# Cross-attention followed by a top-2 mixture-of-experts feed-forward layer

A Trainium2 kernel in raw Bass, and a series of changes to it. Each change is traced through the code, then its result is given.

Each engine runs its own program inside one `nc.Block`, and semaphores alone order them. The `turns` loop computes attention for 16 blocks of 128 tokens, and `pool` scatters normalised rows into the DRAM tensor `x_rows`, grouped by expert. The `tile_turns` loop then runs `NT` = 40 expert tiles: `sp` loads a tile into one of 8 `xg` slots, PE transposes and multiplies, `act` and DVE form the gated hidden layer, and the weighted result goes into one of 16 `yt` slots. `pool` scatters tiles 0 to 37 from `yt` into `y_rows`, adding 16 to `st_y[s]` with s = k % 16, and those counts guard reuse of the `yt` and `ids` slots. The last two tiles are placed by PE products with `chosen_rows`, and `sp` loads `ys` for the final sums once every `st_y` has its full count.

## The inputs

The reference program's inputs, by name, type and shape:

~~~text
x: float32 [16, 128, 128]
ctx_2048: float32 [16, 128, 256]
mask_BxS2_fk1: float32 [16, 128]
g_xattn: float32 [1]
g_ffn: float32 [1]
L0_xattn_W_src: float32 [256, 256]
L0_xattn_b_src: float32 [256]
L0_xattn_W_tgt: float32 [128, 128]
L0_xattn_b_tgt: float32 [128]
L0_xattn_W_out: float32 [128, 256]
L0_xattn_b_out: float32 [128]
L0_ffn_w1: float32 [8, 352, 128]
L0_ffn_w2: float32 [8, 128, 352]
L0_ffn_w3: float32 [8, 352, 128]
L0_ffn_new_w1: float32 [1, 352, 128]
L0_ffn_new_w2: float32 [1, 128, 352]
L0_ffn_new_w3: float32 [1, 352, 128]
L0_ffn_gate_weight: float32 [8, 128]
L0_ffn_new_gate_weight: float32 [1, 128]
L0_ffn_gate_bias: float32 [1]
~~~

## The kernel

This version passes the check below. Parts that the changes do not touch are left out, as marked.

~~~python
from contextlib import ExitStack
import concourse.bass as bass
from concourse import mybir
ALU = mybir.AluOpType
ACT = mybir.ActivationFunctionType
AX = mybir.AxisListType
F32 = mybir.dt.float32
BF16 = mybir.dt.bfloat16
I32 = mybir.dt.int32
F32R = mybir.dt.float32r
P = 128
NB = 16
D = 128
FC = 2
H, HD = 8, 16
HP = 32
UN = 4
NG = NB // UN
GT = UN * P
NE, HID = 9, 352
CH = [0, 128, 224]
NC = len(CH)
KH_POOL, KH_DVE = 1, 2
HH, RH = H // 2, P // 2
NT = 2 * NB + NE - 1
TR, YR = 8, 16
PARTS = [slice(0, 4), slice(4, 8), slice(8, 12), slice(12, 14), slice(14, 16)]
RW = D + 2
SUMMED, BY_PE = 2, (1, 2, 3)
C_ID, C_WEIGHT = D, D + 1
CAP = NB * P + P
EARLY = (TR, TR)
TILES = EARLY + (NT - sum(EARLY),)
PACK, SHIFT = TR // 2, NE
NOWHERE = 1 << 20
SCALE = HD ** -0.5
MASKED = -1.0e30
LN_EPS = 1e-5
TOP_EPS = 1e-20
KNEE = 8.0
FLOOR = -88.72
STRETCH = 1024.0
SWITCH = 3
FIRST = {"ident": P, "head_rows": HH, "gates": 2, "b_key": 1, "b_qry": 1, "b_val": D}
CONSTS = {"mask_t": NB, "b_res": D, "rows_below": P, "experts": NE, "first_rows": NE, "first_ids": 2 * UN, "nowhere": 1, "gate_b": NE, "rows_of": P, "blocks": NB}
ROW_CONSTS = {"first_tiles": NE, "experts_upto": NE * NE, "tiles": NT, "digits": NT}
ROUNDER = 1.5 * 2.0 ** 23
NCTX, WARM = 3, 24
def build(nc, x, ctxT, mask, first, consts, row_consts, w_srcT, w_tgtT, w_outT, w13T, w2T, gateT, x_rows, y_rows, out):
    with ExitStack() as ctx:
        def sb(name, shape, dt=F32):
            return ctx.enter_context(nc.sbuf_tensor(name, shape, dt))
        def ps(name, shape):
            return ctx.enter_context(nc.psum_tensor(name, shape, F32))
        def sem(name):
            return ctx.enter_context(nc.semaphore(name))
# ... lines 57 to 63 left out
        ident, head_rows = part["ident"], part["head_rows"]
        gates, tgates = part["gates"], sb("tgates", [P, 2])
        w_src = sb("w_src", [P, FC, 2 * D])
        w_tgt = sb("w_tgt", [P, D])
        w_out, w_outg = sb("w_out", [P, 2, D]), sb("w_outg", [P, 2, D])
        b_key, b_qry, b_val = part["b_key"], part["b_qry"], part["b_val"]
        b_res, b_resg, mask_t = part["b_res"], sb("b_resg", [P, D]), part["mask_t"]
        bias_b = sb("bias_b", [P, NB * P], BF16)
        share = sb("share", [P, P], BF16)
        minus_half, minus_one, spare = sb("minus_half", [P, UN]), sb("minus_one", [P, UN]), sb("spare", [P, 3 * D], BF16)
        xs = sb("xs", [P, NB, D])
        st1, mv1 = sb("st1", [P, NB, 6]), sb("mv1", [P, NB, 2])
        ve1, rs1 = sb("ve1", [P, NB]), sb("rs1", [P, NB])
        less1, off1 = sb("less1", [P, NB]), sb("off1", [P, NB])
        qT = sb("qT", [P, (NB + 1) * P])
        vals, factors = sb("vals", [P, NB, H, HD + 1]), sb("factors", [P, NB, HD + 1])
        v_cur = sb("v_cur", [P, UN, H, HP])
        less, probs = sb("less", [P, 2, H]), sb("probs", [P, 2, H, P])
        probsT = sb("probsT", [P, 2, H, P])
# ... lines 83 to 86 left out
        GZ = UN * NE
# ... lines 88 to 98 left out
        stage = sb("stage", [P, 2, 2, UN, RW])
        in_tiles, tile_count, tiles_of = sb("in_tiles", [1, NE]), sb("tile_count", [1, NE]), sb("tiles_of", [1, NE])
        upto, end, jump = sb("upto", [1, NE, NE]), sb("end", [1, NE]), sb("jump", [1, NE])
        reach, step_of, used = sb("reach", [1, NE + 1]), sb("step_of", [1, NE]), sb("used", [1, NE + 1])
        jumped, row_f, row_of = sb("jumped", [1, NT, NE]), sb("row_f", [1, NT]), sb("row_of", [1, NT], I32)
        passed, expert_f = sb("passed", [1, NT, NE]), sb("expert_f", [1, NT])
        digits, packed_f = sb("digits", [1, NT]), sb("packed_f", [1, NT // PACK])
        experts_packed = sb("experts_packed", [1, NT // PACK + 1], I32)
        pads = sb("pads", [P, NE, RW])
        ids_in = sb("ids_in", [P, YR], I32)
        xg, xg_high, xg_low, ids, zero = sb("xg", [P, TR, RW]), sb("xg_high", [P, 2, P], F32R), sb("xg_low", [P, 2, P], F32R), sb("ids", [P, YR], I32), sb("zero", [P, 1], I32)
        flat = [t[:].rearrange("p a h t -> p (a h t)") for t in (probs, probsT)]
        gated, hid = (flat[0][:, i * 2 * HID:(i + 1) * 2 * HID].rearrange("p (r h) -> p r h", r=2) for i in range(2))
        hidT = flat[1][:, 0:2 * NC * P].rearrange("p (r c t) -> p r c t", r=2, c=NC)
        yt = vals[:].rearrange("p b h d -> p (b h d)")[:, 0:YR * D].rearrange("p (r d) -> p r d", r=YR)
        kheads = sb("kheads", [P, HH, NB * P])
        ys = kheads[:].rearrange("p h t -> p (h t)")[:, 0:2 * NB * D].rearrange("p (b c d) -> p b c d", b=NB, c=2)
        chosen_rows = kheads[:].rearrange("p h t -> p (h t)")[:, 2 * NB * D:(2 + SUMMED) * NB * P].rearrange("p (s b t) -> p s b t", s=SUMMED, b=NB)
        token, apart = sb("token", [P, SUMMED]), sb("apart", [P, SUMMED, NB])
        w13_high, w13_low = sb("w13_high", [P, NE, 2, HID], F32R), sb("w13_low", [P, NE, 2, HID], F32R)
        with ExitStack() as projections:
            mask_b, ctx_r, xn1, xn1T, kT = (projections.enter_context(nc.sbuf_tensor(n, shape, F32)) for n, shape in (
                ("mask_b", [P, NB * P]), ("ctx_r", [P, NCTX, FC, GT]), ("xn1", [P, 2, UN, D]), ("xn1T", [P, 2, GT]), ("kT", [P, 2, GT])))
        w2 = sb("w2", [P, NE, NC, D])
# ... lines 123 to 129 left out
            "ld_src", "ld_first", "ld_rest", "ld_tgt", "ld_out", "ld_gate", "ld_row"))
        ones_set = sem("ones_set")
        ld_x = [sem(f"ld_x{n}") for n in range(NG)]
        ld_ctx, ld_msk = [sem(f"ld_ctx{n}") for n in range(NG)], [sem(f"ld_msk{n}") for n in range(NG)]
        ld_w2, st_pad = sem("ld_w2"), sem("st_pad")
        ld_w13 = [sem(f"ld_w13_{n}") for n in range(NE // 3)]
        st_rows = [sem(f"st_rows{n}") for n in range(UN)]
        ld_tile = [sem(f"ld_tile{n}") for n in range(TR)]
        st_last = [sem(f"st_last{n}") for n in range(UN)]
        st_y = [sem(f"st_y{n}") for n in range(YR)]
        ld_y = [sem(f"ld_y{n}") for n in range(len(PARTS))]
        x2_stored, x2_back, st_out = sem("x2_stored"), sem("x2_back"), sem("st_out")
        dve_chain, act_chain, pool_set, table_chain = sem("dve_chain"), sem("act_chain"), sem("pool_set"), sem("table_chain")
        scaled_w = sem("scaled_w")
        stats1, var1, rstd1, ln1 = sem("stats1"), sem("var1"), sem("rstd1"), sem("ln1")
        scale1 = sem("scale1")
        xn1_turned, xn1_copied = sem("xn1_turned"), sem("xn1_copied")
        v_mm, k_mm, q_mm, r_mm = sem("v_mm"), sem("k_mm"), sem("q_mm"), sem("r_mm")
        v_done, k_done, q_done, r_done = sem("v_done"), sem("k_done"), sem("q_done"), sem("r_done")
        kh_pool, kh_dve, kh_act, res_done, bias_set = sem("kh_pool"), sem("kh_dve"), sem("kh_act"), sem("res_done"), sem("bias_set")
        v_set, scores, lessened, prob = (sem(n) for n in ("v_set", "scores", "lessened", "prob"))
        pt_a, pt_b, pt_copied, pv, o_copied = sem("pt_a"), sem("pt_b"), sem("pt_copied"), sem("pv"), sem("o_copied")
        o_turned, rdened, normed, ul_turned, ul_copied = (sem(n) for n in ("o_turned", "rdened", "normed", "ul_turned", "ul_copied"))
        o_mm, x2_done, eps_added, var2, rstd2, ln2 = (sem(n) for n in (
            "o_mm", "x2_done", "eps_added", "var2", "rstd2", "ln2"))
        lg_mm, lg_kept, lg_ready, sig_exp, route_chain = (sem(n) for n in (
            "lg_mm", "lg_kept", "lg_ready", "sig_exp", "route_chain"))
        spaced = sem("spaced")
        ids_cast, ids_copied, kept, w_high, w_low = sem("ids_cast"), sem("ids_copied"), sem("kept"), sem("w_high"), sem("w_low")
        pad_set, chosen, ranked, ranks_kept, weighed, label_set, rows_known, table_set = (sem(n) for n in (
            "pad_set", "chosen", "ranked", "ranks_kept", "weighed", "label_set", "rows_known", "table_set"))
        x_turned, x_high, x_low, h1_mm, h3_mm, silu_done, hid_done = (sem(n) for n in (
            "x_turned", "x_high", "x_low", "h1_mm", "h3_mm", "silu_done", "hid_done"))
        hid_turned, hid_copied, y_mm, y_done, y_added = (sem(n) for n in ("hid_turned", "hid_copied", "y_mm", "y_done", "y_added"))
        last_copied, st_zero, token_known, row_chosen, summed, last_out, last_added = sem("last_copied"), sem("st_zero"), sem("token_known"), sem("row_chosen"), sem("summed"), sem("last_out"), sem("last_added")
        block = ctx.enter_context(nc.Block())
        def turns(step):
            for k in range(NB + 1):
                step(k, k % UN, k // UN)
        def routed(k, r, at):
            group, rest = divmod(k - at, UN)
            return group if r == at % UN and 0 <= group < NG else None
        def on(k, lag):
            return 0 <= k - lag < NB
        def after(b, n):
            return b >= n
        def tile_turns(step, between):
            for k in range(NT + 3):
                step(k, k % TR, k // TR)
                between(k)
        def has(k, lag):
            return 0 <= k - lag < NT
        def sum_bank(u):
            return bank[(2, 3, 6, 7)[u]]
        def in_switch(k):
            return k == SWITCH
        def is_last(t):
            return t == NT - 1
        @block.sync
        def _(sp):
            def load_x(n):
                sp.dma_start(xs[:, n * UN:(n + 1) * UN, :], x[:, n * UN:(n + 1) * UN, :]).then_inc(ld_x[n], 16)
            def load_ctx(j):
                cols = slice(j * GT, (j + 1) * GT)
                sp.dma_start(ctx_r[:, j % NCTX, :, :], ctxT[:, :, cols]).then_inc(ld_ctx[j], 16)
            def load_mask(j):
                cols = slice(j * GT, (j + 1) * GT)
                sp.dma_start(mask_b[:, cols], mask[cols].partition_broadcast(P)).then_inc(ld_msk[j], 16)
            def load_w13(n):
                sp.dma_start(w13_low[:, 3 * n:3 * n + 3].bitcast(F32), w13T[3 * n:3 * n + 3].rearrange("e p a b -> p e a b")).then_inc(ld_w13[n], 16)
# ... lines 200 to 219 left out
            sp.dma_start(x_rows[0:NE * CAP].rearrange("(p n r) w -> p n (r w)", p=P, r=NE),
                         pads[:].rearrange("p r w -> p (r w)").unsqueeze(1).to_broadcast([P, CAP // P, NE * RW])).then_inc(st_pad, 16)
            sp.wait_ge(scores, 2 * UN + 1)
            sp.dma_start(w2[:], w2T.rearrange("e p a b -> p e a b")).then_inc(ld_w2, 16)
            sp.dma_start(y_rows.rearrange("(p n) d -> p n d", p=P), pads[:, 0:1, 0:D].to_broadcast([P, 2 * NB, D])).then_inc(st_zero, 16)
            out_tok = out.rearrange("b t d -> (b t) d").rearrange("(p n) d -> p n d", p=P)
            AHEAD = 4
            for n in range(len(EARLY)):
# ... lines 228 to 232 left out
                for p in range(UN):
                    sp.wait_ge(st_rows[p], (NG - len(EARLY) + n) * 32)
                for r in range(TR):
                    if n >= 1:
                        sp.wait_ge(ids_cast, (n - 1) * TR + r + 1)
                        sp.wait_ge(y_done, (n - 1) * TR + r + 1)
                    row = rows[r] if r < AHEAD else sp.value_load(row_of[0:1, n * TR + r:n * TR + r + 1], min_val=0, max_val=NE * CAP)
                    sp.dma_start(xg[:, r, :], x_rows[bass.ds(row, P), :]).then_inc(ld_tile[r], 16)
            sp.wait_ge(rows_known, len(TILES))
            for p in range(UN):
                sp.wait_ge(st_last[p], 32)
            for t in range(sum(EARLY), NT):
                sp.wait_ge(ids_cast, t + 1 - TR)
                sp.wait_ge(y_done, t + 1 - TR)
                row = sp.value_load(row_of[0:1, t:t + 1], min_val=0, max_val=NE * CAP)
                sp.dma_start(xg[:, t % TR, :], x_rows[bass.ds(row, P), :]).then_inc(ld_tile[t % TR], 16)
            sp.wait_ge(x2_stored, 16)
            sp.wait_ge(ln2, NB)
            sp.dma_start(xs[:], out_tok).then_inc(x2_back, 16)
            for place in range(YR):
                sp.wait_ge(st_y[place], len(range(place, NT - SUMMED, YR)) * 16)
            y_tok = y_rows.rearrange("(p n c) d -> p n c d", p=P, c=2)
            sp.wait_ge(x2_back, 16)
            for g, here in enumerate(PARTS):
                sp.dma_start(ys[:, here, :, :], y_tok[:, here, :, :]).then_inc(ld_y[g], 16)
            for g, here in enumerate(PARTS):
                sp.wait_ge(y_added, 2 * g + 2)
                sp.dma_start(out_tok[:, here, :], xs[:, here, :]).then_inc(st_out, 16)
            sp.wait_ge(st_out, 16 * len(PARTS))
        @block.scalar
        def _(act):
# ... lines 264 to 276 left out
            def high(e):
                act.wait_ge(ld_w13[e // 3], 16)
                nc.scalar.copy(w13_high[:, e], w13_low[:, e].bitcast(F32)).then_inc(w_high, 1)
            norm(0)
            def scale_out():
                act.wait_ge(ld_out, 16)
                nc.scalar.activation(tgates[:], gates[:], ACT.Tanh).then_inc(act_chain, 1)
                act.wait_ge(act_chain, 1)
                nc.scalar.activation(w_outg[:], w_out[:], ACT.Copy, scale=tgates[:, 0:1]).then_inc(scaled_w, 1)
            def scale_bias():
                act.wait_ge(ld_rest, 16)
                nc.scalar.activation(b_resg[:], b_res[:], ACT.Copy, scale=tgates[:, 0:1]).then_inc(scaled_w, 1)
            act.wait_ge(ld_first, 16)
            for j in range(NG):
# ... lines 291 to 339 left out
            def sigmoid_exps(g):
                act.wait_ge(lg_ready, g + 1)
                if g >= 1:
                    act.wait_ge(weighed, g)
                nc.scalar.activation(sigs[:], logits[:], ACT.Exp, scale=-1.0).then_inc(sig_exp, 1)
            def turned_back(k):
                act.wait_ge(ul_turned, k - 1)
                if k >= 4:
                    act.wait_ge(o_mm, min(k - 3, NB))
                low, high = 0 if on(k, 2) else 1, 2 if on(k, 3) else 1
                nc.scalar.copy(ulT[:, k % 2, low:high, :], ps_b[:, low * P:high * P].rearrange("p (a t) -> p a t", a=high - low)).then_inc(ul_copied, 1)
# ... lines 351 to 353 left out
            def tile(k, r, i):
                if has(k, 0) and not in_switch(k):
                    act.wait_ge(x_turned, k + 1)
                    if k >= 2:
                        act.wait_ge(h3_mm, k - 1)
                    nc.scalar.copy(xg_high[:, r % 2, :], bank[6][:, 0:P]).then_inc(x_high, 1)
                if has(k, 1):
                    t, q = k - 1, (r - 1) % 2
                    act.wait_ge(h1_mm, t + 1)
                    if t >= 2:
                        act.wait_ge(hid_done, t - 1)
                    nc.scalar.activation(gated[:, q, :], bank[q][:, 0:HID], ACT.Silu).then_inc(silu_done, 1)
                if k == SWITCH - 1:
                    turned_back(NB + 2)
                if has(k, 3) and not in_switch(k):
                    t, place = k - 3, (r - 3) % TR
                    turn = i if r >= 3 else i - 1
                    act.wait_ge(y_mm, t + 1)
                    if t >= YR:
                        act.wait_ge(st_y[t % YR], t // YR * 16)
                    nc.scalar.activation(yt[:, t % YR, :], bank[1 if is_last(t) else 5][:, 0:D], ACT.Copy, scale=xg[:, place, C_WEIGHT:C_WEIGHT + 1]).then_inc(y_done, 1)
                if has(k, 2) and not is_last(k - 2) and not in_switch(k):
                    t, q = k - 2, r % 2
                    act.wait_ge(hid_turned, t + 1)
                    if t >= 2:
                        act.wait_ge(y_mm, t - 1)
                    nc.scalar.copy(hidT[:, q, :, :], bank[4][:, 0:NC * P].rearrange("p (c t) -> p c t", c=NC)).then_inc(hid_copied, 1)
            def between(k):
                if k == SWITCH - 1:
                    nc.scalar.preload_act_table(ACT.Exp)
                    sigmoid_exps(NG - 1)
                    nc.scalar.preload_act_table(ACT.Silu)
            tile_turns(tile, between)
            for u in range(BY_PE[0]):
                act.wait_ge(summed, u + 1)
                nc.scalar.copy(chosen_rows[:, 0, u * UN:(u + 1) * UN, :], sum_bank(u).rearrange("p (b d) -> p b d", b=UN)).then_inc(last_out, 1)
        @block.gpsimd
        def _(pool):
            nc.gpsimd.memset(ones[:], 1.0).then_inc(ones_set, 1)
            nc.gpsimd.memset(minus_half[:], -0.5)
            nc.gpsimd.memset(minus_one[:], -1.0)
            nc.gpsimd.memset(share[:], 1.0 / RH)
            nc.gpsimd.memset(zero[:], 0)
            nc.gpsimd.memset(vals[:, :, :, HD:HD + 1], 1.0)
            nc.gpsimd.memset(pads[:], 0.0).then_inc(pad_set, 1)
            pool.wait_ge(pad_set, 1)
            nc.gpsimd.memset(v_cur[:], 0.0).then_inc(pool_set, 1)
            pool.wait_ge(pool_set, 1)
            def rstd(j):
                here = slice(j * UN, (j + 1) * UN)
                pool.wait_ge(var1, j + 1)
                nc.gpsimd.tensor_tensor(rs1[:, here], ve1[:, here], minus_half[:], ALU.pow).then_inc(scale1, 1)
                nc.gpsimd.tensor_tensor(less1[:, here], mv1[:, here, 0], minus_one[:], ALU.mult).then_inc(scale1, 1)
                pool.wait_ge(scale1, 2 * j + 2)
                nc.gpsimd.tensor_tensor(off1[:, here], less1[:, here], rs1[:, here], ALU.mult).then_inc(rstd1, 1)
            rstd(0)
            pool.wait_ge(ld_first, 16)
            pool.wait_ge(ld_rest, 16)
            nc.gpsimd.tensor_copy(pads[:, :, C_ID], part["nowhere"].to_broadcast([P, NE])).then_inc(pad_set, 1)
            rstd(1)
            pool.wait_ge(scaled_w, 2)
            for j in range(NG):
# ... lines 416 to 423 left out
                here = xs[:, j * UN:(j + 1) * UN, :]
                nc.gpsimd.tensor_tensor(here, here, b_resg[:].unsqueeze(1).to_broadcast([P, UN, D]), ALU.add).then_inc(res_done, 1)
            def step(k, r, i):
                if on(k, 0):
                    if after(k, UN):
                        pool.wait_ge(pv, k - UN + 1)
                    nc.gpsimd.tensor_tensor(v_cur[:, r, :, 0:HD + 1], vals[:, k, :, :], factors[:, k:k + 1, :].to_broadcast([P, H, HD + 1]), ALU.mult).then_inc(v_set, 1)
                if on(k, 3):
                    rstd2_of(k - 3)
# ... lines 433 to 440 left out
            def keep(b):
                par, place = b // UN % 2, b % UN
                pool.wait_ge(ln2, b + 1)
                nc.gpsimd.tensor_copy(stage[:, par, 1, place, 0:D], stage[:, par, 0, place, 0:D]).then_inc(kept, 1)
            def rstd2_of(b):
                q = b % 2
                pool.wait_ge(var2, b + 1)
                nc.gpsimd.tensor_scalar(ve2[:, q:q + 1], mv2[:, q, 1:2], LN_EPS, None, ALU.add).then_inc(eps_added, 1)
                pool.wait_ge(eps_added, b + 1)
                nc.gpsimd.tensor_tensor(rs2[:, q:q + 1], ve2[:, q:q + 1], minus_half[:, 0:1], ALU.pow).then_inc(rstd2, 1)
            spaces = [0]
            def space(n):
                if spaces[0]:
                    pool.wait_ge(spaced, spaces[0])
                nc.gpsimd.memset(spare[:, 0:n], 0.0).then_inc(spaced, 1)
                spaces[0] += 1
                pool.wait_ge(spaced, spaces[0])
            def short_space():
                third = spaces[0] % 3
                if spaces[0] >= 3:
                    pool.wait_ge(spaced, spaces[0] - 2)
                nc.gpsimd.memset(spare[:, third * D:(third + 1) * D], 0.0).then_inc(spaced, 1)
                spaces[0] += 1
            def scatter(g, p, copies=(0, 1)):
                par = g % 2
                pool.wait_ge(label_set, g + 1)
                if g == 0 and p == 0:
                    pool.wait_ge(st_pad, 2 * 16)
                pool.wait_ge(kept, g * UN + p + 1)
                for c in copies:
                    pool.indirect_dma_start(x_rows[:, :], bass.IndirectOffsetOnAxis(ap=slot[:, par, c, p:p + 1], axis=0), stage[:, par, c, p, :], None,
                                            bounds_check=last_slot, oob_is_err=False).then_inc(st_rows[p] if g < NG - 1 else st_last[p], 16)
            pool.wait_ge(v_done, NG + 1)
            pool.wait_ge(q_done, NG + 1)
            pool.wait_ge(bias_set, 2)
            last_slot = pool.to_reg(NE * CAP - 1)
            turns(step)
            last_row = pool.to_reg(2 * NB * P - 1)
            def tile(k, r):
                s = k % YR
                pool.wait_ge(ids_cast, k + 1)
                if k >= YR:
                    pool.wait_ge(st_y[s], k // YR * 16)
                nc.gpsimd.tensor_tensor(ids[:, s:s + 1], ids_in[:, s:s + 1], zero[:], ALU.add).then_inc(ids_copied, 1)
                pool.wait_ge(ids_copied, k + 1)
                if k == 0:
                    pool.wait_ge(st_zero, 16)
                if k < 3 * TR:
                    short_space()
                pool.wait_ge(y_done, k + 1)
                pool.indirect_dma_start(y_rows[:, :], bass.IndirectOffsetOnAxis(ap=ids[:, s:s + 1], axis=0), yt[:, s, :], None,
                                        bounds_check=last_row, oob_is_err=False).then_inc(st_y[s], 16)
            rstd2_of(NB - 2)
            scatter(NG - 2, 0)
            keep(NB - 2)
            rstd2_of(NB - 1)
            scatter(NG - 2, 1)
            scatter(NG - 2, 2)
            keep(NB - 1)
            scatter(NG - 2, 3)
            for k in range(NT - SUMMED):
# ... lines 502 to 506 left out
            for u in range(BY_PE[0]):
                here = slice(u * UN, (u + 1) * UN)
                pool.wait_ge(last_out, u + 1)
                nc.gpsimd.tensor_tensor(xs[:, here, :], xs[:, here, :], chosen_rows[:, 0, here, :], ALU.add).then_inc(last_added, 1)
        @block.vector
        def _(dve):
            links = [0]
            def link(ins):
                links[0] += 1
                ins.then_inc(dve_chain, 1)
                dve.wait_ge(dve_chain, links[0])
# ... lines 518 to 531 left out
            def mask_bias(j):
                cols = slice(j * GT, (j + 1) * GT)
                nc.vector.tensor_scalar(bias_b[:, cols], mask_b[:, cols], 0.0, MASKED, ALU.is_equal, ALU.mult).then_inc(bias_set, 1)
# ... lines 535 to 545 left out
            def low(e):
                dve.wait_ge(w_high, e + 1)
                nc.vector.tensor_tensor(w13_low[:, e], w13_low[:, e].bitcast(F32), w13_high[:, e].bitcast(F32), ALU.subtract).then_inc(w_low, 1)
            def spread(j):
                dve.wait_ge(k_done, j + 2)
                for h in range(KH_POOL, KH_DVE):
                    last = nc.vector.tensor_scalar(kheads[:, h, j * GT:(j + 1) * GT], kT[:, j % 2, :], head_rows[:, h:h + 1], None, ALU.mult)
                last.then_inc(kh_dve, 1)
# ... lines 554 to 581 left out
            LINKS = {"clamp": 1, "keys": 4, "choose": 3, "weigh": 4, "place": 2}
            def route_link(g, stage_name, ins):
                route_links[stage_name] = route_links.get(stage_name, 0) + 1
                before = sum(n for name, n in LINKS.items() if list(LINKS).index(name) < list(LINKS).index(stage_name))
                ins.then_inc(route_chain, 1)
                dve.wait_ge(route_chain, g * sum(LINKS.values()) + before + route_links[stage_name])
# ... lines 588 to 593 left out
            def add_one(g):
                route_links.clear()
                dve.wait_ge(sig_exp, g + 1)
                route_link(g, "keys", nc.vector.tensor_scalar(sigs[:], sigs[:], 1.0, None, ALU.add))
                route_link(g, "keys", nc.vector.reciprocal(sigs[:], sigs[:]))
# ... lines 599 to 604 left out
            def make_keys(g):
                add_one(g)
                above_knee(g)
# ... lines 608 to 623 left out
            def choose(g):
                find_top(g)
                mark_top(g)
            def of_choices(v):
                return v.unsqueeze(1).to_broadcast([P, 2, GZ])
# ... lines 629 to 650 left out
            def label_rows(g):
                nc.vector.tensor_copy(slot[:, g % 2], slot_f[:]).then_inc(label_set, 1)
            def maxima(k, r, half):
                here = slice(half * UN, (half + 1) * UN)
                dve.wait_ge(scores, 2 * k + half + 1)
                nc.vector.tensor_reduce(less[:, r % 2, here], score_ps[:, r % 2, here, :], AX.X, ALU.max, negate=True).then_inc(lessened, 1)
# ... lines 657 to 665 left out
            def norm2(b):
                q, par, place = b % 2, b // UN % 2, b % UN
                dve.wait_ge(rstd2, b + 1)
                if b >= 2 * UN:
                    dve.wait_ge(st_rows[place], (b // UN - 1) * 32)
                nc.vector.scalar_tensor_tensor(stage[:, par, 0, place, 0:D], xs[:, b, :], mv2[:, q, 0:1], rs2[:, q:q + 1].to_broadcast([P, D]),
                                               ALU.subtract, ALU.mult).then_inc(ln2, 1)
            def logits_of(g):
                dve.wait_ge(lg_mm, g * UN + UN)
                nc.vector.tensor_tensor(z[:].rearrange("p (b e) -> p b e", b=UN), ps_b[:, 3 * P:3 * P + GZ].rearrange("p (b e) -> p b e", b=UN),
                                        gate_bb[:].unsqueeze(1).to_broadcast([P, UN, NE]), ALU.add).then_inc(lg_kept, 1)
            def keep_ranks(g):
                dve.wait_ge(ranked, g + 1)
                nc.vector.tensor_tensor(placed[:, g % 2], ps_b[:, 3 * P + GZ:3 * P + 2 * GZ + NE].rearrange("p (b e) -> p b e", e=NE),
                                        placed[:, (g + 1) % 2, UN:UN + 1, :].to_broadcast([P, UN + 1, NE]), ALU.add).then_inc(ranks_kept, 1)
# ... lines 681 to 726 left out
            def table_link(ins):
                table_links[0] += 1
                ins.then_inc(table_chain, 1)
                dve.wait_ge(table_chain, table_links[0])
            def table_span(n):
                return TILES[n], slice(0, TILES[n]), [1, TILES[n], NE]
            def table_counts(n):
                count_tiles(n)
                pass_tiles(n)
# ... lines 736 to 776 left out
            def tokens_of_last():
                for t in range(NT - SUMMED, NT):
                    dve.wait_ge(ld_tile[t % TR], (t // TR + 1) * 16)
                nc.vector.tensor_scalar(token[:], xg[:, TR - SUMMED:TR, C_ID], 0.5, -0.25, ALU.mult, ALU.add).then_inc(token_known, 1)
                dve.wait_ge(token_known, 1)
                nc.vector.tensor_scalar(token[:], token[:], ROUNDER, ROUNDER, ALU.add, ALU.subtract).then_inc(token_known, 1)
                dve.wait_ge(token_known, 2)
                nc.vector.tensor_tensor(apart[:], token[:].unsqueeze(2).to_broadcast([P, SUMMED, NB]), part["blocks"].unsqueeze(1).to_broadcast([P, SUMMED, NB]),
                                        ALU.subtract).then_inc(token_known, 1)
                dve.wait_ge(token_known, 3)
            def choose_rows(u, n):
                here = slice(u * UN, (u + 1) * UN)
                nc.vector.tensor_tensor(chosen_rows[:, n, here], part["rows_of"].unsqueeze(1).to_broadcast([P, UN, P]),
                                        apart[:, n, here].unsqueeze(2).to_broadcast([P, UN, P]), ALU.is_equal).then_inc(row_chosen, 1)
            def cast_ids(t, place, turn):
                dve.wait_ge(ld_tile[place], turn * 16 + 16)
                if t >= YR:
                    dve.wait_ge(ids_copied, t + 1 - YR)
                nc.vector.tensor_copy(ids_in[:, t % YR:t % YR + 1], xg[:, place, C_ID:C_ID + 1]).then_inc(ids_cast, 1)
            def high_in_switch(k, r):
                dve.wait_ge(x_turned, k + 1)
                dve.wait_ge(h3_mm, k - 1)
                nc.vector.tensor_copy(xg_high[:, r % 2, :], bank[6][:, 0:P]).then_inc(x_high, 1)
            def result_in_switch(t):
                dve.wait_ge(y_mm, t + 1)
                nc.vector.tensor_scalar(yt[:, t, :], bank[5][:, 0:D], xg[:, t, C_WEIGHT:C_WEIGHT + 1], None, ALU.mult).then_inc(y_done, 1)
            def turned_in_switch(t):
                dve.wait_ge(hid_turned, t + 1)
                nc.vector.tensor_copy(hidT[:, t % 2, :, :], bank[4][:, 0:NC * P].rearrange("p (c t) -> p c t", c=NC)).then_inc(hid_copied, 1)
            def within(k):
                if k == SWITCH:
# ... lines 808 to 821 left out
            def tile(k, r, i):
                if in_switch(k):
                    high_in_switch(k, r)
                if has(k, 0):
                    dve.wait_ge(x_high, k + 1)
                    if k >= 2:
                        dve.wait_ge(h3_mm, k - 1)
                    nc.vector.tensor_tensor(xg_low[:, r % 2, :], bank[6][:, 0:P], xg_high[:, r % 2, :].bitcast(F32), ALU.subtract).then_inc(x_low, 1)
                within(k)
                if has(k, 1):
                    t, q = k - 1, (r - 1) % 2
                    dve.wait_ge(silu_done, t + 1)
                    dve.wait_ge(h3_mm, t + 1)
                    if t >= 2:
                        dve.wait_ge(hid_turned, t - 1)
                    nc.vector.tensor_tensor(hid[:, q, :], gated[:, q, :], bank[2 + q][:, 0:HID], ALU.mult).then_inc(hid_done, 1)
                if has(k, 3):
                    t, place = k - 3, (r - 3) % TR
                    turn = i if r >= 3 else i - 1
                    if t < NT - SUMMED:
                        cast_ids(t, place, turn)
                if is_last(k - 1):
                    tokens_of_last()
                    dve.wait_ge(hid_turned, NT)
                    dve.wait_ge(y_mm, NT - 2)
                    nc.vector.tensor_copy(hidT[:, (NT - 1) % 2, :, :], bank[0][:, 0:NC * P].rearrange("p (c t) -> p c t", c=NC)).then_inc(last_copied, 1)
            def between(k):
                if k == 0:
# ... lines 850 to 869 left out
            for g, here in enumerate(PARTS):
                u = here.start // UN
                if u in BY_PE:
                    dve.wait_ge(summed, u + 1)
                    base = sum_bank(u)[:, here.start % UN * D:((here.stop - 1) % UN + 1) * D].rearrange("p (b d) -> p b d", d=D)
                else:
                    dve.wait_ge(last_added, u + 1)
                    base = xs[:, here, :]
                dve.wait_ge(ld_y[g], 16)
# ... lines 879 to 883 left out
        def _(pe):
# ... lines 885 to 897 left out
            def keys(j):
                pe.wait_ge(k_done, j + 1)
                for f in range(FC):
                    last = nc.tensor.matmul(bank[1], w_src[:, f, 0:D], ctx_r[:, j % NCTX, f, :], start=(f == 0), stop=(f == FC - 1))
                last.then_inc(k_mm, 1)
# ... lines 903 to 910 left out
            def queries_and_rest(j):
# ... lines 912 to 915 left out
                pe.wait_ge(q_done, j + 1)
                nc.tensor.matmul(bank[2], w_tgt[:], xn1T[:, r, :], start=True, stop=True).then_inc(q_mm, 1)
                pe.wait_ge(scaled_w, 1)
                pe.wait_ge(r_done, j + 1)
# ... lines 920 to 933 left out
            def score_products(k, r, pair, half):
                rows, heads = slice(half * RH, (half + 1) * RH), slice(2 * pair, 2 * pair + 2)
                nc.tensor.matmul(score_ps[:, r % 2, half * HH + 2 * pair:half * HH + 2 * pair + 2, :], qT[rows, k * P:(k + 1) * P],
                                 kheads[rows, heads, k * P:(k + 1) * P], start=(pair == 0), stop=False, tile_position=(half * RH, 0),
                                 skip_group_check=True)
            def score_bias(k, r, half):
                rows = slice(half * RH, (half + 1) * RH)
                nc.tensor.matmul(score_ps[:, r % 2, half * HH:(half + 1) * HH, :], share[rows, :],
                                 bias_b[rows, k * P:(k + 1) * P].unsqueeze(1).to_broadcast([RH, HH, P]),
                                 start=False, stop=True, tile_position=(half * RH, 0), skip_group_check=True).then_inc(scores, 1)
            def step(k, r, i):
                if k == 0:
# ... lines 946 to 996 left out
            def keep_busy(free_bank, times):
                for n in range(times):
                    nc.tensor.matmul(bank[free_bank], ones[:], ones[:].unsqueeze(1).to_broadcast([P, UN, P]), start=True, stop=True)
# ... lines 1000 to 1023 left out
            def gate_and_out(k):
                pe.wait_ge(ul_copied, k - 1)
                if on(k, 3):
                    at = 3 * P + (k - 3) % UN * NE
                    nc.tensor.matmul(ps_b[:, at:at + NE], ulT[:, k % 2, 1, :], gate_w[:], start=True, stop=True).then_inc(lg_mm, 1)
                if on(k, 2):
                    nc.tensor.matmul(ps_b[:, 2 * P:3 * P], ulT[:, k % 2, 0, :], w_outg[:, 1, :], start=True, stop=True).then_inc(o_mm, 1)
            pe.wait_ge(v_done, NG + 1)
            pe.wait_ge(k_done, NG + 1)
# ... lines 1033 to 1045 left out
            def unpack_next(i, n):
                if i * TR + n * PACK < NT:
                    pe.reg_load(late if n % 2 else early, experts_packed[0:1, bass.ds(i * 2 + n, 1)])
            def expert_of(t):
                if t not in unpacked:
                    pack = pe.snap(early if t % TR < PACK else late, min_val=0, max_val=SHIFT ** PACK - 1)
                    unpacked[t] = pe.snap(pack // SHIFT ** (t % PACK) % SHIFT)
                return unpacked[t]
            def hidden(dst, q, e, a):
                def of(w):
                    return w[:, bass.ds(e, 1), a, :].rearrange("p o h -> p (o h)")
# ... lines 1057 to 1060 left out
            def tile(k, r, i):
                if has(k, 0):
                    pe.wait_ge(ld_tile[r], i * 16 + 16)
                    if k >= 1:
                        pe.wait_ge(x_low, k)
                    nc.tensor.transpose(bank[6][:, 0:P], xg[:, r, 0:D], ident).then_inc(x_turned, 1)
                if in_switch(k):
                    gate_and_out(NB + 2)
                if has(k, 1):
                    t, q = k - 1, (r - 1) % 2
                    e = expert_of(k - 1)
                    pe.wait_ge(x_low, t + 1)
                    if t >= 2:
                        pe.wait_ge(hid_done, t - 1)
                    hidden(bank[q], q, e, 0).then_inc(h1_mm, 1)
                    hidden(bank[2 + q], q, e, 1).then_inc(h3_mm, 1)
                if has(k, 0):
                    if r % PACK == PACK - 1:
                        if r == TR - 1 and i < len(EARLY):
                            pe.wait_ge(table_set, i + 2)
                        unpack_next(i, r // PACK + 1)
                    expert_of(k)
                if k == SWITCH - 1:
                    turn_rows(NB + 2)
                if has(k, 3):
                    t3, q3 = k - 3, (r - 3) % 2
                    e3 = expert_of(k - 3)
                    into = bank[5]
                    if is_last(t3):
                        pe.wait_ge(last_copied, 1)
                        into = bank[1]
                    else:
                        pe.wait_ge(hid_copied, t3 + 1)
                        if t3 >= 1:
                            pe.wait_ge(y_done, t3)
                    for c in range(NC):
                        last = nc.tensor.matmul(into[:, 0:D], hidT[:, q3, c, :], w2[:, bass.ds(e3, 1), c, :].rearrange("p o d -> p (o d)"),
                                                start=(c == 0), stop=(c == NC - 1))
                    last.then_inc(y_mm, 1)
                if has(k, 2) and not is_last(k - 2):
                    t2, q2 = k - 2, r % 2
                    pe.wait_ge(hid_done, t2 + 1)
                    if t2 >= 1:
                        pe.wait_ge(hid_copied, t2)
                    for c, c0 in enumerate(CH):
                        last = nc.tensor.transpose(bank[4][:, c * P:(c + 1) * P], hid[:, q2, c0:c0 + P], ident)
                    last.then_inc(hid_turned, 1)
                if is_last(k - 1):
                    pe.wait_ge(hid_done, NT)
                    for c, c0 in enumerate(CH):
                        last = nc.tensor.transpose(bank[0][:, c * P:(c + 1) * P], hid[:, (NT - 1) % 2, c0:c0 + P], ident)
                    last.then_inc(hid_turned, 1)
            def between(k):
                if k == 0:
                    gate_and_out(NB + 1)
                if k == 5:
                    rank(NG - 1)
            tile_turns(tile, between)
            pe.wait_ge(ranks_kept, NG)
            pe.wait_ge(hid_done, NT)
            pe.wait_ge(y_done, NT)
            for u in range(NB // UN):
                if u == BY_PE[0]:
                    pe.wait_ge(x2_back, 16)
                pe.wait_ge(row_chosen, SUMMED * (u + 1))
                for b in range(UN):
                    here = sum_bank(u)[:, b * D:(b + 1) * D]
                    if u in BY_PE:
                        nc.tensor.matmul(here, ident, xs[:, u * UN + b, :], start=True, stop=False)
                    for n in range(SUMMED):
                        last = nc.tensor.matmul(here, chosen_rows[:, n, u * UN + b, :], yt[:, (NT - SUMMED + n) % YR, :], start=(n == 0 and u not in BY_PE), stop=(n == SUMMED - 1))
                last.then_inc(summed, 1)
def kernel(x, ctx_2048, mask_BxS2_fk1, g_xattn, g_ffn, L0_xattn_W_src, L0_xattn_b_src, L0_xattn_W_tgt, L0_xattn_b_tgt,
           L0_xattn_W_out, L0_xattn_b_out, L0_ffn_w1, L0_ffn_w2, L0_ffn_w3, L0_ffn_new_w1, L0_ffn_new_w2, L0_ffn_new_w3,
           L0_ffn_gate_weight, L0_ffn_new_gate_weight, L0_ffn_gate_bias):
    import numpy as np
    import concourse.bacc as bacc
    from concourse.bass_utils import run_bass_kernel_spmd
    def split(a):
        return a.reshape(-1, P, a.shape[1]).transpose(1, 0, 2)
# ... lines 1141 to 1146 left out
    parts = {
# ... lines 1148 to 1165 left out
        "digits": np.tile(float(SHIFT) ** np.arange(PACK), NT // PACK),
# ... lines 1167 to 1187 left out
    args = [nc.dram_tensor(k, v.shape, mybir.dt.from_np(v.dtype), kind="ExternalInput").ap() for k, v in arrays.items()]
    out = nc.dram_tensor("out_0", (NB, P, D), F32, kind="ExternalOutput").ap()
    x_rows = nc.dram_tensor("x_rows", (NE * CAP + P, RW), F32).ap()
    y_rows = nc.dram_tensor("y_rows", (2 * NB * P, D), F32).ap()
# ... lines 1192 to 1195 left out
~~~

## The check

Each version is built for the chip and then run in the instruction-level simulator with its race detector on. The run must end, and the outputs must be finite and agree with the reference within bounds. A version can fail by a data race (a PSUM bank conflict among them), a semaphore race, a deadlock, NaN or inf, wrong values, a read of memory that it has not written, or a refusal by the build. The simulator fills memory that was never written with NaN and refuses most reads of bytes that still belong to an earlier tile.

## Change 1, to the kernel above

~~~diff
--- before.py
+++ after.py
@@ -136,7 +136,7 @@
         st_rows = [sem(f"st_rows{n}") for n in range(UN)]
         ld_tile = [sem(f"ld_tile{n}") for n in range(TR)]
         st_last = [sem(f"st_last{n}") for n in range(UN)]
-        st_y = [sem(f"st_y{n}") for n in range(YR)]
+        st_y = [sem(f"st_y{n}") for n in range(TR)]
         ld_y = [sem(f"ld_y{n}") for n in range(len(PARTS))]
         x2_stored, x2_back, st_out = sem("x2_stored"), sem("x2_back"), sem("st_out")
         dve_chain, act_chain, pool_set, table_chain = sem("dve_chain"), sem("act_chain"), sem("pool_set"), sem("table_chain")
@@ -249,8 +249,8 @@
             sp.wait_ge(x2_stored, 16)
             sp.wait_ge(ln2, NB)
             sp.dma_start(xs[:], out_tok).then_inc(x2_back, 16)
-            for place in range(YR):
-                sp.wait_ge(st_y[place], len(range(place, NT - SUMMED, YR)) * 16)
+            for r in range(TR):
+                sp.wait_ge(st_y[r], (NT // TR - (1 if r >= TR - SUMMED else 0)) * 16)
             y_tok = y_rows.rearrange("(p n c) d -> p n c d", p=P, c=2)
             sp.wait_ge(x2_back, 16)
             for g, here in enumerate(PARTS):
@@ -370,7 +370,7 @@
                     turn = i if r >= 3 else i - 1
                     act.wait_ge(y_mm, t + 1)
                     if t >= YR:
-                        act.wait_ge(st_y[t % YR], t // YR * 16)
+                        act.wait_ge(st_y[place], (turn + 1 - YR // TR) * 16)
                     nc.scalar.activation(yt[:, t % YR, :], bank[1 if is_last(t) else 5][:, 0:D], ACT.Copy, scale=xg[:, place, C_WEIGHT:C_WEIGHT + 1]).then_inc(y_done, 1)
                 if has(k, 2) and not is_last(k - 2) and not in_switch(k):
                     t, q = k - 2, r % 2
@@ -468,6 +468,8 @@
                     pool.wait_ge(st_pad, 2 * 16)
                 pool.wait_ge(kept, g * UN + p + 1)
                 for c in copies:
+                    if g >= NG - 2:
+                        space(3 * D)
                     pool.indirect_dma_start(x_rows[:, :], bass.IndirectOffsetOnAxis(ap=slot[:, par, c, p:p + 1], axis=0), stage[:, par, c, p, :], None,
                                             bounds_check=last_slot, oob_is_err=False).then_inc(st_rows[p] if g < NG - 1 else st_last[p], 16)
             pool.wait_ge(v_done, NG + 1)
@@ -480,7 +482,7 @@
                 s = k % YR
                 pool.wait_ge(ids_cast, k + 1)
                 if k >= YR:
-                    pool.wait_ge(st_y[s], k // YR * 16)
+                    pool.wait_ge(st_y[r], (k // TR + 1 - YR // TR) * 16)
                 nc.gpsimd.tensor_tensor(ids[:, s:s + 1], ids_in[:, s:s + 1], zero[:], ALU.add).then_inc(ids_copied, 1)
                 pool.wait_ge(ids_copied, k + 1)
                 if k == 0:
@@ -489,7 +491,7 @@
                     short_space()
                 pool.wait_ge(y_done, k + 1)
                 pool.indirect_dma_start(y_rows[:, :], bass.IndirectOffsetOnAxis(ap=ids[:, s:s + 1], axis=0), yt[:, s, :], None,
-                                        bounds_check=last_row, oob_is_err=False).then_inc(st_y[s], 16)
+                                        bounds_check=last_row, oob_is_err=False).then_inc(st_y[r], 16)
             rstd2_of(NB - 2)
             scatter(NG - 2, 0)
             keep(NB - 2)
~~~

The change cuts `st_y` to `TR` semaphores while `yt` and `ids` keep `YR` slots, recounts its waits, and adds `space(3 * D)` before late scatters. Two things are to be checked: whether a wait on `st_y[r]` proves that the scatter of tile `k - YR` has landed while tile `k - TR` increments the same semaphore, and whether the final `sp` counts equal all increments of each `st_y[r]`.

The scatter of tile k now adds 16 to `st_y[k % 8]`, while `yt` slot k % 16 is reused 16 tiles later. Take place 2. Tiles 2 and 10 both add to `st_y[2]`, taking it to 16 and then 32. `act` at t = 18 has `turn` 2 and waits for (2 + 1 - 2) * 16 = 16 before it overwrites slot 2, which tile 2's scatter reads.

Tile 10's scatter waits for its ids, for `spaced` and for `y_done` >= 11, and for no `st_y`. `pool` waits on `st_y` only from k = 16, so both scatters can be in flight together. The Trainium skill's page "DMA: Bandwidth & Descriptors" says that 16 engines each add 1 and that two DMAs in flight on one semaphore can fill a count between them. The value 16 can therefore contain increments of tile 10 while some engine still reads slot 2. The wait does not name one scatter; `pool` at k = 18 has the same flaw.

The final counts hold: places 0 to 5 receive five scatters, 80, and places 6 and 7 receive four, 64. `sp` awaits exactly those totals, but the ambiguous wait comes earlier.

Verdict: it fails with a semaphore race.

Result: the version failed with a semaphore race.

~~~text
SemaphoreRace: Activation (I-1411) waits for semaphore $143 st_y2 >= 16, which can be met by Pool (I-1981) (incremented it to 16) and also by Pool (I-2037) (incremented it to 32): on hardware the wait may pass after either.
~~~

## Change 2, to the kernel above

~~~diff
--- before.py
+++ after.py
@@ -70,7 +70,7 @@
         b_res, b_resg, mask_t = part["b_res"], sb("b_resg", [P, D]), part["mask_t"]
         bias_b = sb("bias_b", [P, NB * P], BF16)
         share = sb("share", [P, P], BF16)
-        minus_half, minus_one, spare = sb("minus_half", [P, UN]), sb("minus_one", [P, UN]), sb("spare", [P, 3 * D], BF16)
+        minus_half, minus_one = sb("minus_half", [P, UN]), sb("minus_one", [P, UN])
         xs = sb("xs", [P, NB, D])
         st1, mv1 = sb("st1", [P, NB, 6]), sb("mv1", [P, NB, 2])
         ve1, rs1 = sb("ve1", [P, NB]), sb("rs1", [P, NB])
@@ -154,7 +154,6 @@
             "o_mm", "x2_done", "eps_added", "var2", "rstd2", "ln2"))
         lg_mm, lg_kept, lg_ready, sig_exp, route_chain = (sem(n) for n in (
             "lg_mm", "lg_kept", "lg_ready", "sig_exp", "route_chain"))
-        spaced = sem("spaced")
         ids_cast, ids_copied, kept, w_high, w_low = sem("ids_cast"), sem("ids_copied"), sem("kept"), sem("w_high"), sem("w_low")
         pad_set, chosen, ranked, ranks_kept, weighed, label_set, rows_known, table_set = (sem(n) for n in (
             "pad_set", "chosen", "ranked", "ranks_kept", "weighed", "label_set", "rows_known", "table_set"))
@@ -448,19 +447,6 @@
                 nc.gpsimd.tensor_scalar(ve2[:, q:q + 1], mv2[:, q, 1:2], LN_EPS, None, ALU.add).then_inc(eps_added, 1)
                 pool.wait_ge(eps_added, b + 1)
                 nc.gpsimd.tensor_tensor(rs2[:, q:q + 1], ve2[:, q:q + 1], minus_half[:, 0:1], ALU.pow).then_inc(rstd2, 1)
-            spaces = [0]
-            def space(n):
-                if spaces[0]:
-                    pool.wait_ge(spaced, spaces[0])
-                nc.gpsimd.memset(spare[:, 0:n], 0.0).then_inc(spaced, 1)
-                spaces[0] += 1
-                pool.wait_ge(spaced, spaces[0])
-            def short_space():
-                third = spaces[0] % 3
-                if spaces[0] >= 3:
-                    pool.wait_ge(spaced, spaces[0] - 2)
-                nc.gpsimd.memset(spare[:, third * D:(third + 1) * D], 0.0).then_inc(spaced, 1)
-                spaces[0] += 1
             def scatter(g, p, copies=(0, 1)):
                 par = g % 2
                 pool.wait_ge(label_set, g + 1)
@@ -485,8 +471,6 @@
                 pool.wait_ge(ids_copied, k + 1)
                 if k == 0:
                     pool.wait_ge(st_zero, 16)
-                if k < 3 * TR:
-                    short_space()
                 pool.wait_ge(y_done, k + 1)
                 pool.indirect_dma_start(y_rows[:, :], bass.IndirectOffsetOnAxis(ap=ids[:, s:s + 1], axis=0), yt[:, s, :], None,
                                         bounds_check=last_row, oob_is_err=False).then_inc(st_y[s], 16)
~~~

The change deletes `spare`, `spaced`, `space` and `short_space`, together with the memset that `pool` issued before each of the first `3 * TR` scatters into `y_rows`. Two things are to be checked: whether `ids_copied`, `st_zero` and `y_done` alone order each scatter after all that it reads and overwrites, and whether no remaining line uses any of the deleted names.

The scatter of tile k reads `ids[:, s:s + 1]` and `yt[:, s, :]` and writes `y_rows`. `pool` writes the ids column with `tensor_tensor` and waits for `ids_copied` >= k + 1, so that write has completed on all its cores. It waits for `y_done` >= k + 1, so the `yt` slot is filled. At k = 0 it waits for `st_zero`, so the zero fill of `y_rows` has landed before the first scatter, and every later scatter stands behind that wait. Reuse is guarded by `st_y`: `act` and `pool` both wait for `t // YR * 16` or `k // YR * 16` before rewriting slot s. The removed memset wrote only `spare`, and `spaced` was awaited only inside the two removed helpers, so no other ordering passed through them.

`spare` appeared in its allocation and in the two memsets. `spaced` appeared in its allocation and in the helpers. `short_space` was called once, under `if k < 3 * TR`, and that call goes too; no printed line calls `space`, and `scatter` issues its DMAs without it. The names vanish together with their uses, and only a delay is lost.

Verdict: it passes the check.

Result: the version passed the check.

## Change 3, to the kernel above

This one passes the check and is taken as given; later changes start from it.

~~~diff
--- before.py
+++ after.py
@@ -161,7 +161,7 @@
         x_turned, x_high, x_low, h1_mm, h3_mm, silu_done, hid_done = (sem(n) for n in (
             "x_turned", "x_high", "x_low", "h1_mm", "h3_mm", "silu_done", "hid_done"))
         hid_turned, hid_copied, y_mm, y_done, y_added = (sem(n) for n in ("hid_turned", "hid_copied", "y_mm", "y_done", "y_added"))
-        last_copied, st_zero, token_known, row_chosen, summed, last_out, last_added = sem("last_copied"), sem("st_zero"), sem("token_known"), sem("row_chosen"), sem("summed"), sem("last_out"), sem("last_added")
+        last_copied, st_zero, token_known, row_chosen, summed, last_out, last_added, base_added = sem("last_copied"), sem("st_zero"), sem("token_known"), sem("row_chosen"), sem("summed"), sem("last_out"), sem("last_added"), sem("base_added")
         block = ctx.enter_context(nc.Block())
         def turns(step):
             for k in range(NB + 1):
@@ -468,6 +468,8 @@
                     pool.wait_ge(st_pad, 2 * 16)
                 pool.wait_ge(kept, g * UN + p + 1)
                 for c in copies:
+                    if g >= NG - 2:
+                        space(3 * D)
                     pool.indirect_dma_start(x_rows[:, :], bass.IndirectOffsetOnAxis(ap=slot[:, par, c, p:p + 1], axis=0), stage[:, par, c, p, :], None,
                                             bounds_check=last_slot, oob_is_err=False).then_inc(st_rows[p] if g < NG - 1 else st_last[p], 16)
             pool.wait_ge(v_done, NG + 1)
~~~

## Change 4, on top of change 3

~~~diff
--- before.py
+++ after.py
@@ -161,7 +161,7 @@
         x_turned, x_high, x_low, h1_mm, h3_mm, silu_done, hid_done = (sem(n) for n in (
             "x_turned", "x_high", "x_low", "h1_mm", "h3_mm", "silu_done", "hid_done"))
         hid_turned, hid_copied, y_mm, y_done, y_added = (sem(n) for n in ("hid_turned", "hid_copied", "y_mm", "y_done", "y_added"))
-        last_copied, st_zero, token_known, row_chosen, summed, last_out, last_added, base_added = sem("last_copied"), sem("st_zero"), sem("token_known"), sem("row_chosen"), sem("summed"), sem("last_out"), sem("last_added"), sem("base_added")
+        last_copied, st_zero, token_known, row_chosen, summed, last_out, last_added = sem("last_copied"), sem("st_zero"), sem("token_known"), sem("row_chosen"), sem("summed"), sem("last_out"), sem("last_added")
         block = ctx.enter_context(nc.Block())
         def turns(step):
             for k in range(NB + 1):
@@ -491,7 +491,7 @@
                     short_space()
                 pool.wait_ge(y_done, k + 1)
                 pool.indirect_dma_start(y_rows[:, :], bass.IndirectOffsetOnAxis(ap=ids[:, s:s + 1], axis=0), yt[:, s, :], None,
-                                        bounds_check=last_row, oob_is_err=False).then_inc(st_y[s], 16)
+                                        bounds_check=last_row, oob_is_err=False).then_inc(st_y[r], 16)
             rstd2_of(NB - 2)
             scatter(NG - 2, 0)
             keep(NB - 2)
~~~

The change removes the semaphore `base_added` and makes the `y_rows` scatter in `pool` increment `st_y[r]` where it incremented `st_y[s]`. Two things are to be checked: whether the waits of `act`, `pool` and `sp` on `st_y[TR]` to `st_y[YR - 1]` can still be met, and whether each wait on a lower `st_y` still names the scatter that last read the slot.

In the version it starts from, no printed line uses `base_added`, so its removal leaves no open name. The scatter now adds 16 to `st_y[k % 8]`, with k from 0 to 37, so `st_y[8]` to `st_y[15]` stay at 0. `act` waits for `st_y[8]` >= 16 at t = 24, `pool` waits for it at k = 24, and `sp` asks for 32. These waits can never be met.

On the lower half each semaphore now serves two `yt` slots. `st_y[2]` gets 16 from tile 2, slot 2, and 16 more from tile 10, slot 10. At t = 18 `act` waits for `st_y[2]` >= 16 to learn that slot 2 has been read. `pool` can issue tile 10's scatter after `y_done` >= 11, which `act` raises at t = 10, and awaits no `st_y` until k = 16. The `space` calls in `scatter` wait only on `spaced`.

The two scatters can overlap, and each delivers its 16 as one increment per DMA engine. Sixteen may be reached by a mixture while tile 2 is unfinished, so the wait names neither scatter. In `act` t = 18 comes before t = 24, so the semaphore race precedes the permanent stop.

Verdict: it fails with a semaphore race.

Result: the version failed with a semaphore race.

~~~text
SemaphoreRace: Activation (I-1419) waits for semaphore $143 st_y2 >= 16, which can be met by Pool (I-1989) (incremented it to 16) and also by Pool (I-2045) (incremented it to 32): on hardware the wait may pass after either.
~~~
